# A change to a kernel

A Trainium2 kernel in raw Bass. Each change is traced through the code before it is run; then its result is given, and at the end why.

## The inputs

From the reference program:

~~~python
kernel_name = 'mk_xattn_ffn_d2_seqx_r8_d925c9'
~~~

The reference program's inputs, by name, type and shape:

~~~text
x: float32 [4, 512, 128]
ctx_1024: float32 [4, 77, 128]
L0_xattn_conv_w: float32 [4, 128, 128]
L0_xattn_conv_b: float32 [128]
L0_ffn_routing_W: float32 [8, 128]
L0_ffn_expert_bias: float32 [8]
L0_ffn_sW1: float32 [128, 64]
L0_ffn_sb1: float32 [64]
L0_ffn_sW2: float32 [64, 128]
L0_ffn_sb2: float32 [128]
L0_ffn_rW1: float32 [8, 128, 64]
L0_ffn_rb1: float32 [8, 64]
L0_ffn_rW2: float32 [8, 64, 128]
L0_ffn_rb2: float32 [8, 128]
L1_xattn_Wq: float32 [128, 128]
L1_xattn_bq: float32 [128]
L1_xattn_Wk: float32 [128, 128]
L1_xattn_bk: float32 [128]
L1_xattn_Wv: float32 [128, 128]
L1_xattn_bv: float32 [128]
L1_xattn_Wo: float32 [128, 128]
L1_xattn_bo: float32 [128]
L1_ffn_W_exp: float32 [128, 512]
L1_ffn_b_exp: float32 [512]
L1_ffn_up_weights: float32 [9, 256, 2, 2]
L1_ffn_up_bias: float32 [512]
L1_ffn_down_weights: float32 [9, 256, 2, 2]
L1_ffn_W_con: float32 [512, 128]
L1_ffn_b_con: float32 [128]
L1_ffn_down_bias: float32 [128]
~~~

## The kernel

This version passes the check below. Parts that the changes do not touch are left out, as marked.

~~~python
from contextlib import ExitStack
import concourse.bass as bass
from concourse import mybir
F32 = mybir.dt.float32
F32R = mybir.dt.float32r
BF16 = mybir.dt.bfloat16
ALU = mybir.AluOpType
ACT = mybir.ActivationFunctionType
AX = mybir.AxisListType
P = 128
EPS = 1e-5
def two_layer_block(nc, inp, out):
    x, ctx_in = inp["x"], inp["ctx_1024"]
    B, S, D = x.shape
    C = ctx_in.shape[1]
    NT = S // P
    RATE = inp["L0_xattn_conv_w"].shape[0]
    HALF = S // 2
    TC = (C - RATE) // RATE + 1
    E, HE = inp["L0_ffn_rb1"].shape
    NJ = E * HE // P
    HID = inp["L1_ffn_W_exp"].shape[1]
    NH = HID // P
    HEADS = 16
    HD = D // HEADS
    NG = D // 32
    HG = HEADS // NG
    SCALE = float(HD) ** -0.5
    NB = 3
    CUT1 = HALF - TC - P
    CUT3 = S - C - 3 * P
    CW = 96
    ctx = ExitStack()
    with ctx:
# ... lines 35 to 38 left out
        X = sb("X", [P, B, NT, D])
        XS = sb("XS", [P, B, NT, D])
        xc = sb("xc", [B * TC, RATE, D])
        xcn = sb("xcn", [B * TC, RATE, D])
        cpad = sb("cpad", [P, B, RATE, P])
        convw = sb("convw", [P, RATE, D])
        comp = sb("comp", [P, B, D])
        convb = sb("convb", [1, D])
        convm = sb("convm", [1, P])
        nrm = sb("nrm", [P, 2, NT, D])
# ... lines 49 to 57 left out
        cstat = sb("cstat", [B * TC, RATE, 6])
        cmv = sb("cmv", [B * TC, RATE, 2])
        cve = sb("cve", [B * TC, RATE])
        crs = sb("crs", [B * TC, RATE])
# ... lines 62 to 65 left out
        ident = sb("ident", [P, P])
        identb = sb("identb", [P, P], BF16)
        rows = sb("rows", [32, P])
        cols = sb("cols", [P, 32])
        w1 = sb("w1", [P, E * HE + HE])
        w2 = sb("w2", [P, NJ + 1, D])
        ebias = sb("ebias", [P, E])
        tri = sb("tri", [P, E, E])
        lg = sb("lg", [P, NT, E])
        nlg = sb("nlg", [P, NT, E])
        el = sb("el", [P, NT, E])
        sp = sb("sp", [P, NT, E])
        rt = sb("rt", [P, NT, E])
        top = sb("top", [P, NT, 8])
        roots = sb("roots", [P, NT, 2])
        beats = sb("beats", [P, NT, E, E])
        ties = sb("ties", [P, NT, E, E])
        rank = sb("rank", [P, NT, E])
        cnat = sb("cnat", [P, NT, CW])
        res = sb("res", [P, 2, NT, E])
        c24 = sb("c24", [P, NT, NB, E], BF16)
        cT24 = sb("cT24", [NB * E, S], BF16)
        sel8 = sb("sel8", [NB * E, E])
        sel = sb("sel", [NB * E, E, HE], BF16)
        sil = sb("sil", [P, NJ, S])
        g = sb("g", [P, 2, NJ + 1, S])
        wq = sb("wq", [P, D])
        wk = sb("wk", [P, D])
        wv = sb("wv", [P, D])
        wo = sb("wo", [P, D])
        bvb = sb("bvb", [P, D])
        bob = sb("bob", [P, D])
        bfin = sb("bfin", [P, D])
        bfin2 = sb("bfin2", [P, D])
        cx = sb("cx", [C, B, D])
        cxT = sb("cxT", [P, B * C])
        kf = sb("kf", [P, B * C])
        kh = sb("kh", [P, B * C], F32R)
        kl = sb("kl", [P, B * C], F32R)
        KR = sb("KR", [96, NG, B * C], F32R)
        hm = sb("hm", [96, HG])
        ones_p = sb("ones_p", [P, HG, C])
        KS = sb("KS", [P, NG, B, HG, C], F32R)
        VA = sb("VA", [C, B, HEADS, 32])
# ... lines 110 to 116 left out
        pe_ = sil[0:C, :, :]
# ... lines 118 to 120 left out
        an = sb("an", [P, NT, D])
# ... lines 122 to 128 left out
        MR = sb("MR", [P, 3, 2, NH, 8])
# ... lines 130 to 132 left out
        G0 = sb("G0", [P, 2, NH, P])
        G1 = sb("G1", [P, 2, NH, P])
        G2 = US[:, :, :, :].rearrange("p u t (v k) -> p u t v k", k=P)
        U = sb("U", [P, 2, NH, D + 2])
        V = sb("V", [P, 2, NH, D])
        wup = sb("wup", [P, HID])
        bup = sb("bup", [P, NH])
        ge = g
        bank = [ctx.enter_context(nc.psum_tensor(f"bank{i}", [P, S], F32)) for i in range(8)]
# ... lines 142 to 148 stand in the diff
        beats_ready a_ready cnat_z comb_ready combT_ps combT_ready hid_ps silu_done gate_ps gated y_ps x2_done
        cxT_ps cxT_ready k_ps kf_ready k_split KR_ready KS_ready KS_ones v_ps VA_z VA_ready
        q_ps qf_ready q_split a_ps max_done mx_z mx_ready mT_ps mT_ready
        s_ps exp_done pv_done us_ready ut_ps an_ready anT_ps aT_ready o_ps bo_added x3_done
        ones_ready M_ready mid_stored M_sorted MR_ready G_ready wexpT_ps bf_ps bf_ready wup_ps wup_ready bup_ready
        hid1_ps gelu_done y1_ps bfin_sum bfin_added x4_done stored""".split()
        s = {n: sem(n) for n in names}
# ... lines 156 to 160 left out
        R_RB1, R_SB1, R_BQ, R_BK, R_BE, R_UB, R_RW = 0, 4, 5, 6, 7, 11, 15
        NR = R_RW + E
# ... lines 163 to 168 left out
        def _(sp_):
            dma = sp_.dma_start
            def load_shifted(b0, b1):
                bs = slice(b0, b1)
                for t in range(2):
                    dma(XS[:, bs, t, :], x[bs, TC + P * t:TC + P * t + P, :].rearrange("b p d -> p b d")).then_inc(ld_xs[b0 > 0], 16)
                dma(XS[:, bs, 2, :], x[bs, HALF + C:HALF + C + P, :].rearrange("b p d -> p b d")).then_inc(ld_xs[b0 > 0], 16)
                dma(XS[0:CUT3, bs, 3, :], x[bs, HALF + C + P:S, :].rearrange("b p d -> p b d")).then_inc(ld_xs[b0 > 0], 16)
                dma(XS[CUT3:P, bs, 3, :], ctx_in[bs, :, :].rearrange("b p d -> p b d")).then_inc(ld_xs[b0 > 0], 16)
            def load_stream(b0, b1):
                dma(X[:, b0:b1, :, :].rearrange("p b t d -> p (b t) d"),
                    x[b0:b1].rearrange("b (t p) d -> p (b t) d", p=P)).then_inc(ld_x[b0 > 0], 16)
            def row(name):
                return inp[name].rearrange("(a d) -> a d", a=1)
            for b in range(B):
                dma(xc[TC * b:TC * b + TC, :, :],
                    x[b, HALF:HALF + TC * RATE, :].rearrange("(j r) d -> j r d", r=RATE)).then_inc(s["ld_xc"], 16)
            load_shifted(0, 1)
# ... lines 187 to 192 stand in the diff
                           (R_BE, inp["L1_ffn_b_exp"].rearrange("(a d) -> a d", d=P)),
                           (R_UB, inp["L1_ffn_up_bias"].rearrange("(a d) -> a d", d=P))):
# ... lines 195 to 204 stand in the diff
            dma(w2[HE + E:HE + E + 1, NJ, :], row("L0_ffn_sb2")).then_inc(s["ld_w2"], 16)
            W = [inp["L1_ffn_up_weights"], inp["L1_ffn_down_weights"]]
# ... lines 207 to 214 stand in the diff
                dma(BW[g64, 0, :, :, :].rearrange("g (m k) r c -> g m (k r c)", m=3),
                    W[u][0:3].rearrange("m (g k) r c -> g m (k r c)", k=4)).then_inc(s["ld_bw"], 16)
                dma(BW[g64, 2, :, :, :].rearrange("g n r c -> g n (r c)"),
                    W[u][6:9].rearrange("m (k g) r c -> g (m k) (r c)", k=4)).then_inc(s["ld_bw"], 16)
            sp_.wait_ge(s["bw_sorted"], 32)
            for u in range(2):
                dma(BW[64 * u:64 * u + 64, 1, :, :, :].rearrange("g n r c -> g n (r c)"),
# ... lines 222 to 228 stand in the diff
                r = slice(32 * gq, 32 * gq + 32)
                for at, src in ((0, kh), (32, kl), (64, kh)):
                    dma(KR[at:at + 32, gq, :].bitcast(F32), src[r, :].bitcast(F32)).then_inc(s["KR_ready"], 16)
            sp_.wait_ge(s["M_ready"], 1)
            dma(mid_dram.rearrange("i p j -> p i j"), Mo[:, 1, :, :]).then_inc(s["mid_stored"], 16)
            dma(mh_dram[0].rearrange("u (g i) j -> (u g) (i j)", i=8),
                Mo[:, 0, :, :].rearrange("p i j -> p (i j)")).then_inc(s["M_sorted"], 16)
            for u in range(2):
                dma(mh_dram[2, u].rearrange("(i g) j -> g i j", i=8), Mo[64 * u:64 * u + 64, 2, :, :]).then_inc(s["M_sorted"], 16)
            sp_.wait_ge(s["mid_stored"], 16)
            dma(mh_dram[1].rearrange("u (a i c) j -> (u a) i (c j)", a=8, i=8),
                mid_dram.rearrange("i (n c) j -> n i (c j)", c=8)).then_inc(s["M_sorted"], 16)
            sp_.wait_ge(s["M_sorted"], 16 * 4)
            for d in range(3):
                dma(MR[:, d, :, :, :].rearrange("p u t j -> p (u t) j"),
                    mh_dram[d].rearrange("u (t p) j -> p (u t) j", p=P)).then_inc(s["MR_ready"], 16)
            def stack_q(b, gq):
# ... lines 246 to 250 left out
                for at, src in ((0, qh), (32, qh), (64, ql)):
                    dma(QS[at:at + 32, u, gq, :].bitcast(F32), src[r, u, :].bitcast(F32)).then_inc(ld_Q[u][gq], 16)
            def stack_max(b):
# ... lines 254 to 257 left out
                for gq in range(NG):
                    dma(QS[96:128, u, gq, :].bitcast(F32), mT[32 * gq:32 * gq + 32, u, :].bitcast(F32)).then_inc(ld_M[u], 16)
# ... lines 260 to 270 left out
            for b in range(B):
                sp_.wait_ge(s["x4_done"], b + 1)
                dma(out[b].rearrange("(t p) d -> p t d", p=P), X[:, b, :, :]).then_inc(s["stored"], 16)
            sp_.wait_ge(s["stored"], 16 * B)
        @block.gpsimd
        def _(pool):
            gp = nc.gpsimd
            n = [0]
            def step(ins):
                n[0] += 1
                ins.then_inc(s["pool_step"], 1)
                pool.wait_ge(s["pool_step"], n[0])
            gp.memset(rows[:, :], 0.0).then_inc(s["rows_z"], 1)
            step(gp.memset(ident[:, :], 0.0))
            gp.affine_select(out=ident[:, :], in_=ident[:, :], compare_op=ALU.not_equal, fill=1.0, base=0,
                             pattern=[[-1, P]], channel_multiplier=1).then_inc(s["ident_ready"], 1)
            gp.memset(cpad[:, :, :, :], 0.0).then_inc(s["consts_ready"], 1)
# ... lines 288 to 297 left out
            step(gp.memset(convm[:, :], 0.0))
            step(gp.memset(convm[:, CUT1:P], 1.0))
            def shift_scales(b):
# ... lines 301 to 307 left out
                gp.tensor_tensor(srs[:, u, :], srs[:, u, :], raw[:, :], ALU.add).then_inc(s["s0_ready"], 1)
# ... lines 309 to 311 left out
            def count_beaten(b):
                pool.wait_ge(s["compared"], b + 1)
                step(gp.tensor_tensor(ties[:, :, :, :].rearrange("p t e f -> p t (e f)"),
                                      ties[:, :, :, :].rearrange("p t e f -> p t (e f)"),
                                      tri[:, :, :].rearrange("p e f -> p (e f)").unsqueeze(1).broadcast_to((P, NT, E * E)), ALU.mult))
                gp.tensor_tensor(beats[:, :, :, :].rearrange("p t e f -> p (t e f)"),
                                 beats[:, :, :, :].rearrange("p t e f -> p (t e f)"),
                                 ties[:, :, :, :].rearrange("p t e f -> p (t e f)"), ALU.add).then_inc(s["beats_ready"], 1)
            def roots_of(b):
                pool.wait_ge(s["sp_ready"], b + 1)
                gp.tensor_tensor(roots[:, :, :], top[:, :, 0:2], phalf[:, :, :], ALU.pow).then_inc(s["a_ready"], 1)
            pool.wait_ge(s["conv_ve"], 1)
            gp.tensor_tensor(crs[:, :], cve[:, :], mhalf[0:B * TC, :], ALU.pow).then_inc(s["conv_rstd"], 1)
            shift_scales(0)
            step(gp.memset(tri[:, :, :], 1.0))
            gp.affine_select(out=tri[:, :, :], in_=tri[:, :, :], compare_op=ALU.is_gt, fill=0.0, base=0,
# ... lines 328 to 333 stand in the diff
                if m == 0:
                    pool.wait_ge(s["ld_bw"], 16 * 6)
                lo = 2 ** m
                hi = 4 // lo
                src, dst = m % 2, 1 - m % 2
                for d in range(3):
                    Mi = M[:, src, d, :, :].rearrange("p i (h c l) -> p i h c l", c=2, l=lo)
                    Wm = BW[:, d, m::3, :, :] if d == 1 else BW[:, d, 4 * m:4 * m + 4, :, :]
                    for r in range(2):
                        for c, t_ in ((0, pa), (1, pb)):
                            w_ = Wm[:, :, r, c].rearrange("p (h l) -> p h l", l=lo).unsqueeze(1).broadcast_to((P, 8, hi, lo))
# ... lines 345 to 347 left out
                for d in range(3):
                    Mn = M[:, dst, d, :, :].rearrange("p i (h c l) -> p i h c l", c=2, l=lo)
                    for r in range(2):
                        a_ = pa[:, r, d, :].rearrange("p (i h l) -> p i h l", i=8, l=lo)
                        b_ = pb[:, r, d, :].rearrange("p (i h l) -> p i h l", i=8, l=lo)
                        last = gp.tensor_tensor(Mn[:, :, :, r, :], a_, b_, ALU.add)
# ... lines 354 to 360 left out
            def head_keys(gqs):
                pool.wait_ge(s["KR_ready"], 16 * 3 * NG)
                pool.wait_ge(s["masks_ready"], 1)
                for gq in gqs:
                    for b in range(B):
                        gp.tensor_tensor(KS[0:96, gq, b, :, :],
                                         KR[:, gq, C * b:C * b + C].bitcast(F32).unsqueeze(1).broadcast_to((96, HG, C)),
                                         hm[:, :].unsqueeze(2).broadcast_to((96, HG, C)), ALU.mult).then_inc(s["KS_ready"], 1)
            def digit_matrix(u, d):
                for t in range(NH):
                    if d == 0:
                        last = gp.tensor_tensor(G0[:, u, t, :].rearrange("p (k j) -> p k j", j=8),
                                                MR[:, 0, u, t, :].unsqueeze(1).broadcast_to((P, 16, 8)),
                                                mk0[:, :].unsqueeze(2).broadcast_to((P, 16, 8)), ALU.mult)
                    elif d == 1:
                        for b6 in range(2):
                            last = gp.tensor_tensor(G1[:, u, t, 64 * b6:64 * b6 + 64].rearrange("p (j k) -> p j k", k=8),
                                                    MR[:, 1, u, t, :].unsqueeze(2).broadcast_to((P, 8, 8)),
                                                    mk1[:, b6, :].unsqueeze(1).broadcast_to((P, 8, 8)), ALU.mult)
                    else:
                        last = gp.tensor_tensor(G2[:, u, t, :, :].rearrange("p v (c k) -> p (v c) k", k=64),
                                                MR[:, 2, u, t, :].unsqueeze(2).broadcast_to((P, 8, 64)),
                                                mk2[:, :].unsqueeze(1).broadcast_to((P, 8, 64)), ALU.mult)
                last.then_inc(s["G_ready"], 1)
            def add_row(b, k, row_, done):
                pool.wait_ge(s["ln_nrm"], k)
                gp.tensor_tensor(X[:, b, :, :], X[:, b, :, :], row_[:, :].unsqueeze(1).broadcast_to((P, NT, D)),
                                 ALU.add).then_inc(s[done], 1)
            for b in range(B):
# ... lines 390 to 401 left out
                if b == 1:
                    block_stage(1)
                    step(gp.memset(ones_p[96:128, :, :], 0.0))
                    for at in (0, HG):
                        last = gp.affine_select(out=ones_p[96:128, :, :], in_=ones_p[96:128, :, :], compare_op=ALU.not_equal,
                                                fill=1.0, base=-at, pattern=[[-1, HG], [0, C]], channel_multiplier=1)
                        if at == 0:
# ... lines 409 to 416 stand in the diff
                    head_keys((0,))
                    gp.memset(mx[:, :, :, :].bitcast(F32), 0.0).then_inc(s["mx_z"], 1)
            head_keys((1, 2, 3))
            pool.wait_ge(s["MR_ready"], 16 * 3)
            digit_matrix(0, 0)
            rstd_of(B + 1)
# ... lines 423 to 429 stand in the diff
            add_row(1, B + 2, bob, "bo_added")
            gp.tensor_tensor(bfin[:, :], bfin[:, :], bfin2[:, :], ALU.add).then_inc(s["bfin_sum"], 1)
            for b in range(2, B):
                rstd_of(B + b)
                add_row(b, B + b + 1, bob, "bo_added")
            pool.wait_ge(s["bfin_sum"], 1)
            for b in range(B):
                rstd_of(2 * B + b)
                add_row(b, 2 * B + b + 1, bfin, "bfin_added")
        @block.scalar
        def _(act_):
            sc = nc.scalar
            n = [0]
            def step(ins):
                n[0] += 1
                ins.then_inc(s["act_step"], 1)
                act_.wait_ge(s["act_step"], n[0])
            def copy_nT(k):
                act_.wait_ge(s["tp_ps"], k + 1)
                sc.copy(nT[:, k % 2, :], bank[T_BANK(k)][:, :]).then_inc(s["nT_ready"], 1)
            def copy_q(b):
                act_.wait_ge(s["q_ps"], b + 1)
                if b >= 1:
                    act_.wait_ge(s["q_split"], b)
                sc.activation(qf[:, :], bank[min(b, 1)][:, :], ACT.Identity, bias=cols[:, R_BQ:R_BQ + 1]).then_inc(s["qf_ready"], 1)
            sc.preload_act_table_set("natural_log_exp_and_others")
            act_.wait_ge(s["conv_tp"], 1)
            act_.wait_ge(s["consts_ready"], 1)
            sc.copy(cpad[:, :, :, CUT1:P].rearrange("p b r j -> p r b j"),
# ... lines 459 to 464 stand in the diff
                    sc.preload_act_table_set("natural_log_exp_and_others")
                act_.wait_ge(s["lg_ready"], b + 1)
# ... lines 467 to 472 stand in the diff
                    hb = bank[2 + ((NJ + 1) * b + j) % 2]
                    if j < NJ:
                        if b >= 1:
                            act_.wait_ge(s["gated"], NJ * (b - 1) + j + 1)
                        sc.activation(sil[:, j, :], hb[:, :], ACT.Silu,
                                      bias=cols[:, R_RB1 + j:R_RB1 + j + 1]).then_inc(s["silu_done"], 1)
                    else:
                        if b >= 2:
                            act_.wait_ge(s["y_ps"], b - 1)
                        sc.activation(g[0:HE, b % 2, NJ, :], hb[0:HE, :], ACT.Silu,
                                      bias=cols[0:HE, R_SB1:R_SB1 + 1]).then_inc(s["silu_done"], 1)
# ... lines 484 to 495 stand in the diff
                        last = sc.copy(KS[96:128, gq, :, :, :].rearrange("p b i c -> p b (i c)"),
                                       ones_p[96:128, :, :].rearrange("p i c -> p (i c)").unsqueeze(1).broadcast_to((32, B, HG * C)))
                    last.then_inc(s["KS_ones"], 1)
            copy_q(0)
            act_.wait_ge(s["wexpT_ps"], 1)
            sc.copy(U[:, 0, :, 0:D], bank[7][:, :].rearrange("p (t d) -> p t d", t=NH))
            sc.copy(U[:, 0, :, D:D + 2], cols[:, R_BE:R_BE + NH].unsqueeze(2).broadcast_to((P, NH, 2))).then_inc(s["bf_ready"], 1)
            def copy_butterfly(c):
                k, part = divmod(c, 3)
                act_.wait_ge(s["bf_ps"], c + 1)
                if part < 2:
                    sc.copy(U[:, (k + 1) % 2, 2 * part:2 * part + 2, :],
                            bank[4 + 3 * part][:, 0:2 * (D + 2)].rearrange("p (t d) -> p t d", t=2)).then_inc(s["bf_ready"], 1)
                else:
                    sc.copy(V[:, (k + 1) % 2, :, :], bank[5][:, :].rearrange("p (t d) -> p t d", t=NH)).then_inc(s["bf_ready"], 1)
            def weights_of(h):
                act_.wait_ge(s["s_ps"], h + 1)
                if h >= 4:
                    act_.wait_ge(s["pv_done"], h - 3)
                sc.activation(pe_[:, h % 4, :], bank[4 + h % 2][0:C, :], ACT.Exp, scale=SCALE).then_inc(s["exp_done"], 1)
            def copy_values(q):
                act_.wait_ge(s["pv_done"], HG * (q + 1))
                if q >= 2 * NG:
                    act_.wait_ge(s["ut_ps"], NT * (q // NG - 1))
                sc.copy(US[:, q // NG % 2, q % NG, :], bank[6 + q % 2][:, :]).then_inc(s["us_ready"], 1)
            bf = [0]
            for b in range(-1, B):
                for i in range(HEADS):
# ... lines 524 to 536 left out
                    if i == 10 and b + 1 < B:
                        act_.wait_ge(s["mT_ps"], b + 2)
                        if b >= 1:
                            act_.wait_ge(ld_M[(b + 1) % 2], 16 * NG * ((b + 1) // 2))
                        sc.copy(mT[:, (b + 1) % 2, :], bank[0][:, :]).then_inc(s["mT_ready"], 1)
                    if i == 15 and b >= 1:
                        act_.wait_ge(s["anT_ps"], b)
                        sc.copy(aT[:, (b - 1) % 2, :], bank[0][:, :]).then_inc(s["aT_ready"], 1)
                if b == -1:
# ... lines 546 to 548 left out
                    act_.wait_ge(s["wup_ps"], 1)
                    sc.copy(wup[:, :], bank[7][:, :]).then_inc(s["wup_ready"], 1)
            copy_values(NG * B - 1)
            def gelu(k):
                act_.wait_ge(s["hid1_ps"], k + 1)
                if k == 0:
                    act_.wait_ge(s["bup_ready"], 1)
                b, j = divmod(k, NH)
                if b >= 2:
                    act_.wait_ge(s["y1_ps"], b - 1)
                sc.activation(ge[:, b % 2, j, :], bank[2 + k % 2][:, :], ACT.Gelu, bias=bup[:, j:j + 1]).then_inc(s["gelu_done"], 1)
            copy_nT(2 * B)
            for j in range(NH):
                gelu(j)
            act_.wait_ge(s["anT_ps"], B)
            sc.copy(aT[:, (B - 1) % 2, :], bank[0][:, :]).then_inc(s["aT_ready"], 1)
            for b in range(1, B):
                copy_nT(2 * B + b)
                for j in range(NH):
                    gelu(NH * b + j)
        @block.vector
        def _(dve):
            v = nc.vector
            n = [0]
            def step(ins):
                n[0] += 1
                ins.then_inc(s["dve_step"], 1)
                dve.wait_ge(s["dve_step"], n[0])
            def moments(src, st, mv_, ve_, ready):
# ... lines 578 to 583 left out
                v.tensor_scalar(ve_, mv_[:, :, 1], EPS, None, ALU.add).then_inc(s[ready], 1)
# ... lines 585 to 589 left out
            def shift_add(b):
# ... lines 591 to 596 left out
                step(v.tensor_tensor(X[:, b, :, :], X[:, b, :, :], XS[:, b, :, :], ALU.add))
                if b == 0:
                    dve.wait_ge(s["conv_ps"], 1)
                    v.tensor_tensor(X[:, 0, 1, :], X[:, 0, 1, :], bank[4][:, 0:D], ALU.add).then_inc(s["x1_done"], 1)
                else:
                    v.tensor_tensor(X[:, b, 1, :], X[:, b, 1, :], comp[:, b, :], ALU.add).then_inc(s["x1_done"], 1)
# ... lines 603 to 613 left out
            def normalise(b, k):
                stream_moments(b, k)
                scale_rows(b, k)
            def logits(b):
                dve.wait_ge(s["logits_ps"], b + 1)
                if b == 0:
                    dve.wait_ge(s["ld_rows"], 16 * 8)
                else:
                    dve.wait_ge(s["beats_ready"], b)
                step(v.tensor_tensor(lg[:, :, :], bank[0][:, 0:NT * E].rearrange("p (t e) -> p t e", e=E),
                                     ebias[:, :].unsqueeze(1).broadcast_to((P, NT, E)), ALU.add))
                v.scalar_tensor_tensor(out=nlg[:, :, :], in0=lg[:, :, :], scalar=-1.0, in1=lg[:, :, :],
                                       op0=ALU.mult, op1=ALU.min).then_inc(s["lg_ready"], 1)
                other = lg[:, :, :].unsqueeze(2).broadcast_to((P, NT, E, E))
                own = lg[:, :, :].unsqueeze(3).broadcast_to((P, NT, E, E))
                v.tensor_tensor(beats[:, :, :, :], other, own, ALU.is_gt)
                v.tensor_tensor(ties[:, :, :, :], other, own, ALU.is_equal).then_inc(s["compared"], 1)
            def softplus(b):
                dve.wait_ge(s["ln_ready"], b + 1)
                v.scalar_tensor_tensor(out=sp[:, :, :], in0=lg[:, :, :], scalar=0.0, in1=rt[:, :, :],
                                       op0=ALU.max, op1=ALU.add)
                step(v.tensor_scalar(res[:, 0, :, :], el[:, :, :], 1.0, -1.0, ALU.add, ALU.add))
                step(v.tensor_tensor(res[:, 1, :, :], el[:, :, :], res[:, 0, :, :], ALU.subtract))
                step(v.tensor_tensor(sp[:, :, :], sp[:, :, :], res[:, 1, :, :], ALU.add))
# ... lines 638 to 642 left out
            def combine(b):
                dve.wait_ge(s["beats_ready"], b + 1)
                step(v.tensor_reduce(rank[:, :, :], beats[:, :, :, :], axis=AX.X, op=ALU.add))
# ... lines 646 to 650 left out
                comb = cnat[:, :, HE:HE + E]
                for r in range(2):
                    last = v.scalar_tensor_tensor(out=res[:, r, :, :], in0=rank[:, :, :], scalar=float(r),
                                                  in1=roots[:, :, r:r + 1].broadcast_to((P, NT, E)), op0=ALU.is_equal, op1=ALU.mult)
                step(last)
                step(v.tensor_tensor(comb, res[:, 0, :, :], res[:, 1, :, :], ALU.add))
# ... lines 657 to 660 left out
            def gate(b):
                for j in range(NJ):
                    dve.wait_ge(s["gate_ps"], NJ * b + j + 1)
                    dve.wait_ge(s["silu_done"], (NJ + 1) * b + j + 1)
# ... lines 665 to 667 left out
            def add_to_stream(b, src, done):
                v.tensor_tensor(X[:, b, :, :].rearrange("p t d -> p (t d)"), X[:, b, :, :].rearrange("p t d -> p (t d)"),
                                src[:, :], ALU.add).then_inc(s[done], 1)
# ... lines 671 to 674 left out
            v.tensor_copy(identb[:, :], ident[:, :])
            v.tensor_reduce(mk0[:, :], ident[:, :].rearrange("p (k j) -> p k j", j=8), axis=AX.X, op=ALU.add)
            v.tensor_reduce(mk1[:, :, :], ident[:, :].rearrange("p (b j k) -> p b k j", b=2, k=8), axis=AX.X, op=ALU.add)
            v.tensor_tensor(mk2[:, :], ident[:, 0:64], ident[:, 64:128], ALU.add)
            v.tensor_reduce(hm[:, :], ident[0:96, :].rearrange("p (b i d) -> p i b d", b=NG, d=HD), axis=AX.XY, op=ALU.add)
            step(v.tensor_reduce(sel8[:, :], ident[0:NB * E, 0:NB * E].rearrange("p (s e) -> p e s", s=NB), axis=AX.X, op=ALU.add))
            v.tensor_copy(sel[:, :, :], sel8[:, :].unsqueeze(2).broadcast_to((NB * E, E, HE))).then_inc(s["masks_ready"], 1)
            dve.wait_ge(s["ld_xc"], 16 * B)
# ... lines 683 to 685 left out
            for r in range(RATE):
# ... lines 687 to 689 left out
            normalise(0, 0)
            shift_moments(1)
            dve.wait_ge(s["conv_ps"], B)
            step(v.tensor_copy(comp[:, 1:B, :].rearrange("p b d -> p (b d)"), bank[6][:, D:B * D]))
            for b in range(B):
                logits(b)
                if b + 1 < B:
                    shift_add(b + 1)
                else:
                    dve.wait_ge(s["x2_done"], 1)
                stream_moments((b + 1) % B, b + 1)
                softplus(b)
                scale_rows((b + 1) % B, b + 1)
# ... lines 703 to 723 stand in the diff
                if b >= 2:
                    for gq in range(NG):
                        dve.wait_ge(ld_Q[u][gq], 48 * (b // 2))
                step(v.tensor_copy(qh[:, u, :], qf[:, :]))
                v.tensor_tensor(ql[:, u, :], qf[:, :], qh[:, u, :].bitcast(F32), ALU.subtract).then_inc(s["q_split"], 1)
            def maximum(b, k):
                gq, t = divmod(k, NT)
                k = NT * NG * b + k
                dve.wait_ge(s["a_ps"], k + 1)
                v.tensor_reduce(nm[:, t, HG * gq:HG * gq + HG], bank[2 + k % 2][:, 0:HG * C].rearrange("p (i c) -> p i c", i=HG),
# ... lines 734 to 743 left out
            def divide(b, t):
# ... lines 745 to 748 left out
                step(v.reciprocal(rec[:, t % 2, :], pt[:, :, HD]))
                v.tensor_tensor(an[:, t, :].rearrange("p (h d) -> p h d", d=HD), pt[:, :, 0:HD],
                                rec[:, t % 2, :].unsqueeze(2).broadcast_to((P, HEADS, HD)), ALU.mult).then_inc(s["an_ready"], 1)
            def add_o(b):
                dve.wait_ge(s["o_ps"], b + 1)
                dve.wait_ge(s["bo_added"], b + 1)
                add_to_stream(b, bank[1], "x3_done")
            split_q(0)
            dve.wait_ge(s["x2_done"], 2)
            normalise(1, B + 1)
            add_y(B - 1)
            for b in range(-1, B):
# ... lines 761 to 771 left out
                if b == -1:
                    dve.wait_ge(s["bf_ready"], 1 + 8)
                    v.tensor_tensor(bup[:, :], U[:, 1, :, D], cols[:, R_UB:R_UB + NH], ALU.add).then_inc(s["bup_ready"], 1)
                if b + 3 < B:
                    dve.wait_ge(s["x2_done"], b + 4)
                    normalise(b + 3, B + b + 3)
                if b == B - 1:
                    dve.wait_ge(s["x3_done"], 1)
                    normalise(0, 2 * B)
                if b >= 1:
                    divide(b - 1, 2)
                    divide(b - 1, 3)
                    add_o(b - 1)
            for t in range(NT):
                divide(B - 1, t)
            dve.wait_ge(s["x3_done"], 2)
# ... lines 788 to 802 stand in the diff
                last = tp(bank[5][:, r * B * TC:(r + 1) * B * TC], xcn[:, r, :], ident[0:B * TC, 0:B * TC])
# ... lines 804 to 817 stand in the diff
                    last = tp(bank[T_BANK(k)][:, P * t:P * t + P], nrm[:, k % 2, t, :], ident[:, :])
                last.then_inc(s["tp_ps"], 1)
            def route(b):
                pe.wait_ge(s["nT_ready"], b + 1)
                if b == 0:
                    pe.wait_ge(s["cols_ready"], 1)
                for t in range(NT):
                    last = mm(bank[0][:, E * t:E * t + E], nT[:, b % 2, P * t:P * t + P], cols[:, R_RW:R_RW + E], start=True, stop=True)
                last.then_inc(s["logits_ps"], 1)
# ... lines 827 to 841 stand in the diff
                        transposed_rows(b + 1)
                    k = (NJ + 1) * b + j
                    m = P if j < NJ else HE
                    if j >= 2:
                        pe.wait_ge(s["silu_done"], k - 1)
                    mm(bank[2 + k % 2][0:m, :], w1[:, P * j:P * j + m], nT[:, u, :], start=True, stop=True).then_inc(s["hid_ps"], 1)
                pe.wait_ge(s["comb_ready"], b + 1)
                if b == 0:
                    pe.wait_ge(s["masks_ready"], 1)
                    pe.wait_ge(s["x1_done"], 2)
                else:
                    pe.wait_ge(s["x2_done"], b)
                for t in range(NT):
# ... lines 855 to 890 stand in the diff
                for t in range(NT):
                    for j in [NJ] + list(range(NJ)):
                        kk = P if j < NJ else HE + E + 1
                        if t == 0 and j < NJ:
                            pe.wait_ge(s["gated"], NJ * b + j + 1)
                        last = mm(bank[6][:, P * t:P * t + P], g[0:kk, u, j, P * t:P * t + P], w2[0:kk, j, :],
                                  start=(j == NJ), stop=(j == NJ - 1))
                last.then_inc(s["y_ps"], 1)
            def butterfly(c):
# ... lines 900 to 903 left out
                if part == 2:
                    pe.wait_ge(s["G_ready"], 2 * k + 2)
                    if k == 0:
                        pe.wait_ge(s["ld_wcon"], 16)
# ... lines 908 to 911 left out
                w, o = (D + 2, bank[4 + 3 * part]) if up else (D, bank[5])
                for i, t in enumerate((2 * part, 2 * part + 1) if up else range(NH)):
                    for t_ in (range(NH) if d == 2 else (t,)):
                        m = G2[:, 1 - up, t_, t, :] if d == 2 else (G0, G1)[d][:, 1 - up, t, :]
                        last = mm(o[:, w * i:w * i + w], m, src[:, t_, :], start=(t_ == 0 or d < 2), stop=(t_ == NH - 1 or d < 2))
                last.then_inc(s["bf_ps"], 1)
            def score(b, k):
                gq, t = divmod(k, NT)
                u = b % 2
                if k == 0 and b == 0:
                    pe.wait_ge(s["silu_done"], (NJ + 1) * B)
# ... lines 923 to 928 left out
                mm(bank[2 + k % 2][:, 0:HG * C], QS[0:96, u, gq, P * t:P * t + P],
                   KS[0:96, gq, b, :, :].rearrange("p i c -> p (i c)"), start=True, stop=True).then_inc(s["a_ps"], 1)
            def shifted_score(h):
# ... lines 932 to 941 left out
                mm(bank[4 + h % 2][0:C, :], KS[:, gq, b, i % HG, :], QS[:, b % 2, gq, :], start=True, stop=True).then_inc(s["s_ps"], 1)
            def weighted(h):
# ... lines 944 to 948 left out
                mm(bank[6 + q % 2][at:at + 32, :], VA[:, b, i, :], pe_[:, h % 4, :], start=True, stop=True).then_inc(s["pv_done"], 1)
            def rows_of_values(b, t):
# ... lines 951 to 953 left out
                if t == 1 and b:
                    pe.wait_ge(s["x3_done"], b)
# ... lines 956 to 959 left out
                for gq in range(NG):
                    last = tp(bank[UT_BANKS[t]][:, P * gq:P * gq + P], US[:, b % 2, gq, P * t:P * t + P], ident[:, :])
                last.then_inc(s["ut_ps"], 1)
            def attended(b):
                pe.wait_ge(s["an_ready"], NT * (b + 1))
                for t in range(NT):
                    last = tp(bank[0][:, P * t:P * t + P], an[:, t, :], ident[:, :])
                last.then_inc(s["anT_ps"], 1)
            def project(b):
                pe.wait_ge(s["aT_ready"], b + 1)
                for t in range(NT):
                    last = mm(bank[1][:, P * t:P * t + P], aT[:, b % 2, P * t:P * t + P], wo[:, :], start=True, stop=True)
                last.then_inc(s["o_ps"], 1)
            def maxima_by_rows(b):
# ... lines 974 to 976 left out
                for t in range(NT):
                    last = tp(bank[0][:, P * t:P * t + P], mx[:, t, :, :].bitcast(F32).rearrange("p q c -> p (q c)"), ident[:, :])
                last.then_inc(s["mT_ps"], 1)
            bf = [0]
            for b in range(-1, B):
# ... lines 982 to 1011 left out
                if b == -1:
# ... lines 1013 to 1016 left out
                    for t in range(NH):
                        last = tp(bank[7][:, P * t:P * t + P], U[:, 1, t, 0:D], ident[:, :])
# ... lines 1019 to 1021 left out
            def expand(k):
                b, j = divmod(k, NH)
                pe.wait_ge(s["nT_ready"], 2 * B + b + 1)
                if k >= 2:
                    pe.wait_ge(s["gelu_done"], k - 1)
                mm(bank[2 + k % 2][:, :], wup[:, P * j:P * j + P], nT[:, b % 2, :], start=True, stop=True).then_inc(s["hid1_ps"], 1)
# ... lines 1028 to 1037 left out
            project(B - 1)
            transposed_rows(2 * B + 1)
            for b in range(B):
                if b:
                    for j in range(NH):
                        expand(NH * b + j)
                    if b + 1 < B:
# ... lines 1045 to 1054 stand in the diff
    import numpy as np
    import concourse.bacc as bacc
    from concourse.bass_utils import run_bass_kernel_spmd
    nc = bacc.Bacc("TRN2", target_bir_lowering=False, num_devices=1)
    arrays, aps = {}, {}
    for name, a in inputs.items():
        a = np.ascontiguousarray(a)
# ... lines 1062 to 1068 left out
~~~

## The check

Each version is built for the chip and then run in the instruction-level simulator with its race detector on. The run must end, and the outputs must be finite and agree with the reference within bounds. A version can fail by a data race, a semaphore race, a deadlock, NaN or inf, wrong values, a read of memory that it has not written, or a refusal by the build. The simulator fills memory that was never written with NaN and refuses most reads of bytes that still belong to an earlier tile. The race detector takes semaphore waits and drains, with what follows from them, as order. Queue order serves between TensorE's matmuls and transposes, except in the row-tile case below; on another engine it does not order a compute instruction's write after an earlier compute instruction's read, whatever the distance. It also counts as data races, when nothing orders them, two engines on one PSUM bank and 32-partition quadrant, reads included; two matmuls from different row tiles of one tiling mode into one bank and quadrant; and two Pool instructions in which different Q7 cores both read or both write the same 16 partitions, the cores being counted from each operand's start partition. A wait on an engine's compute instruction covers its earlier compute instructions. Most reads of SBUF or PSUM bytes last written under another tensor's name are refused, padding included.

## Change 1, to the kernel above

~~~diff
--- before.py
+++ after.py
@@ -142,7 +142,7 @@
         bw_dram = nc.dram_tensor("bw_dram", (2, 4, 24, 32), F32, kind="Internal").ap()
         mid_dram = nc.dram_tensor("mid_dram", (8, P, 8), F32, kind="Internal").ap()
         mh_dram = nc.dram_tensor("mh_dram", (3, 2, HID, 8), F32, kind="Internal").ap()
-        names = """ld_xc ld_conv ld_rows ld_w1 ld_w2 ld_bc ld_cx ld_wa ld_wexp ld_wcon bw_sorted ld_bw
+        names = """ld_xc ld_conv ld_rows ld_w1 ld_w2 ld_bc ld_cx ld_wa ld_wk ld_wv ld_wexp ld_wcon bw_sorted ld_bw
         rows_z ident_ready consts_ready masks_ready cols_ps cols_ready pool_step dve_step act_step
         conv_ve conv_rstd conv_nrm conv_tp conv_T conv_ps s0_ve s0_ready x1_done
         ve_ready rstd_ready ln_nrm tp_ps nT_ready logits_ps lg_ready compared ln_ready sp_ready
@@ -187,6 +187,7 @@
             load_stream(0, 1)
             dma(convw[:, :, :], inp["L0_xattn_conv_w"].rearrange("r i o -> i r o")).then_inc(s["ld_conv"], 16)
             dma(convb[:, :], row("L0_xattn_conv_b")).then_inc(s["ld_conv"], 16)
+            dma(cx[:, :, :], ctx_in.rearrange("b c d -> c b d")).then_inc(s["ld_cx"], 16)
             sp_.wait_ge(s["rows_z"], 1)
             for r, src in ((R_RW, inp["L0_ffn_routing_W"]), (R_RB1, inp["L0_ffn_rb1"].rearrange("(j e) h -> j (e h)", j=NJ)),
                            (R_BQ, row("L1_xattn_bq")), (R_BK, row("L1_xattn_bk")),
@@ -195,10 +196,13 @@
                 dma(rows[r:r + src.shape[0], :], src).then_inc(s["ld_rows"], 16)
             dma(rows[R_SB1:R_SB1 + 1, 0:HE], row("L0_ffn_sb1")).then_inc(s["ld_rows"], 16)
             dma(ebias[:, :], row("L0_ffn_expert_bias").broadcast_to((P, E))).then_inc(s["ld_rows"], 16)
+            dma(w1[:, 0:E * HE].rearrange("p (e h) -> p e h", e=E), inp["L0_ffn_rW1"].rearrange("e d h -> d e h")).then_inc(s["ld_w1"], 16)
+            dma(w1[:, E * HE:], inp["L0_ffn_sW1"]).then_inc(s["ld_w1"], 16)
+            dma(wk[:, :], inp["L1_xattn_Wk"]).then_inc(s["ld_wk"], 16)
             load_shifted(1, B)
             load_stream(1, B)
-            dma(w1[:, 0:E * HE].rearrange("p (e h) -> p e h", e=E), inp["L0_ffn_rW1"].rearrange("e d h -> d e h")).then_inc(s["ld_w1"], 16)
-            dma(w1[:, E * HE:], inp["L0_ffn_sW1"]).then_inc(s["ld_w1"], 16)
+            dma(wv[:, :], inp["L1_xattn_Wv"]).then_inc(s["ld_wv"], 16)
+            dma(bvb[:, :], row("L1_xattn_bv").broadcast_to((P, D))).then_inc(s["ld_wv"], 16)
             dma(w2[:, 0:NJ, :], inp["L0_ffn_rW2"].rearrange("e h d -> (e h) d").rearrange("(j p) d -> p j d", p=P)).then_inc(s["ld_w2"], 16)
             dma(w2[0:HE, NJ, :], inp["L0_ffn_sW2"]).then_inc(s["ld_w2"], 16)
             dma(w2[HE:HE + E, NJ, :], inp["L0_ffn_rb2"]).then_inc(s["ld_w2"], 16)
@@ -207,8 +211,7 @@
             for u in range(2):
                 dma(bw_dram[u].rearrange("k n f -> n k f"),
                     W[u][3:6].rearrange("m (a k c) r s -> (m a) k (c r s)", a=8, k=4)).then_inc(s["bw_sorted"], 16)
-            dma(cx[:, :, :], ctx_in.rearrange("b c d -> c b d")).then_inc(s["ld_cx"], 16)
-            for t, n in ((wq, "Wq"), (wk, "Wk"), (wv, "Wv"), (wo, "Wo")):
+            for t, n in ((wq, "Wq"), (wo, "Wo")):
                 dma(t[:, :], inp["L1_xattn_" + n]).then_inc(s["ld_wa"], 16)
             for u in range(2):
                 g64 = slice(64 * u, 64 * u + 64)
@@ -222,7 +225,7 @@
                     bw_dram[u].rearrange("k n f -> (k n f)").rearrange("(n g f) -> g n f", g=64, f=4)).then_inc(s["ld_bw"], 16)
             dma(wexp[:, :], inp["L1_ffn_W_exp"]).then_inc(s["ld_wexp"], 16)
             dma(V[:, 0, :, :], inp["L1_ffn_W_con"].rearrange("(t p) d -> p t d", p=P)).then_inc(s["ld_wcon"], 16)
-            for t, n in ((bvb, "L1_xattn_bv"), (bob, "L1_xattn_bo"), (bfin, "L1_ffn_b_con"), (bfin2, "L1_ffn_down_bias")):
+            for t, n in ((bob, "L1_xattn_bo"), (bfin, "L1_ffn_b_con"), (bfin2, "L1_ffn_down_bias")):
                 dma(t[:, :], row(n).broadcast_to((P, D))).then_inc(s["ld_bc"], 16)
             sp_.wait_ge(s["k_split"], 1)
             for gq in range(NG):
@@ -328,6 +331,8 @@
                              pattern=[[1, E], [-1, E]], channel_multiplier=0)
             step(gp.memset(cnat[:, :, :], 0.0))
             gp.memset(cnat[:, :, HE + E:HE + E + 1], 1.0).then_inc(s["cnat_z"], 1)
+            step(gp.memset(VA[:, :, :, :], 0.0))
+            gp.memset(VA[:, :, :, HD:HD + 1], 1.0).then_inc(s["VA_z"], 1)
             rstd_of(0)
             shift_scales(1)
             def block_stage(m):
@@ -409,8 +414,6 @@
                             step(last)
                     last.then_inc(s["ones_ready"], 1)
                     pool.wait_ge(s["ones_ready"], 1)
-                    step(gp.memset(VA[:, :, :, :], 0.0))
-                    gp.memset(VA[:, :, :, HD:HD + 1], 1.0).then_inc(s["VA_z"], 1)
                 if b == 2:
                     block_stage(2)
                     blocks_out()
@@ -423,7 +426,7 @@
             digit_matrix(1, 2)
             digit_matrix(0, 1)
             digit_matrix(1, 1)
-            pool.wait_ge(s["ld_bc"], 64)
+            pool.wait_ge(s["ld_bc"], 48)
             add_row(0, B + 1, bob, "bo_added")
             digit_matrix(0, 2)
             digit_matrix(1, 0)
@@ -459,6 +462,8 @@
                     bank[5][:, 0:RATE * B * TC].rearrange("p (r b j) -> p r b j", r=RATE, b=B)).then_inc(s["conv_T"], 1)
             act_.wait_ge(s["cols_ps"], 1)
             sc.copy(cols[:, 0:NR], bank[7][:, 0:NR]).then_inc(s["cols_ready"], 1)
+            act_.wait_ge(s["cxT_ps"], 1)
+            sc.copy(cxT[:, :], bank[5][:, 0:B * C]).then_inc(s["cxT_ready"], 1)
             copy_nT(0)
             for b in range(B):
                 if b:
@@ -467,6 +472,9 @@
                 step(sc.activation(el[:, :, :], nlg[:, :, :], ACT.Exp))
                 sc.activation(rt[:, :, :], el[:, :, :], ACT.Ln, bias=1.0).then_inc(s["ln_ready"], 1)
                 for j in range(NJ + 1):
+                    if b == 0 and j == 2:
+                        act_.wait_ge(s["k_ps"], 1)
+                        sc.activation(kf[:, :], bank[7][:, 0:B * C], ACT.Identity, bias=cols[:, R_BK:R_BK + 1]).then_inc(s["kf_ready"], 1)
                     if j == NJ:
                         copy_nT(b + 1)
                     act_.wait_ge(s["hid_ps"], (NJ + 1) * b + j + 1)
@@ -484,12 +492,6 @@
                 act_.wait_ge(s["combT_ps"], b + 1)
                 sc.copy(cT24[:, :], bank[6][0:NB * E, 0:S // 2].bitcast(BF16))
                 sc.copy(g[HE:HE + E + 1, b % 2, NJ, :], bank[1][HE:HE + E + 1, :]).then_inc(s["combT_ready"], 1)
-                if b == 1:
-                    act_.wait_ge(s["cxT_ps"], 1)
-                    sc.copy(cxT[:, :], bank[7][:, 0:B * C]).then_inc(s["cxT_ready"], 1)
-                if b == 1:
-                    act_.wait_ge(s["k_ps"], 1)
-                    sc.activation(kf[:, :], bank[7][:, 0:B * C], ACT.Identity, bias=cols[:, R_BK:R_BK + 1]).then_inc(s["kf_ready"], 1)
                 if b >= 2:
                     act_.wait_ge(s["ones_ready"], 1)
                     for gq in (2 * b - 4, 2 * b - 3):
@@ -703,21 +705,21 @@
                 if b >= 1:
                     add_y(b - 1)
                 combine(b)
+                if b == 0:
+                    dve.wait_ge(s["v_ps"], 1)
+                    dve.wait_ge(s["ld_wv"], 32)
+                    dve.wait_ge(s["VA_z"], 1)
+                    for b_ in range(B):
+                        last = v.tensor_tensor(VA[:, b_, :, 0:HD], bank[5][0:C, D * b_:D * b_ + D].rearrange("p (h d) -> p h d", d=HD),
+                                               bvb[0:C, :].rearrange("p (h d) -> p h d", d=HD), ALU.add)
+                    last.then_inc(s["VA_ready"], 1)
                 if b + 2 < B:
                     shift_moments(b + 2)
                 gate(b)
-                if b == 1:
+                if b == 0:
                     dve.wait_ge(s["kf_ready"], 1)
                     step(v.tensor_copy(kh[:, :], kf[:, :]))
                     v.tensor_tensor(kl[:, :], kf[:, :], kh[:, :].bitcast(F32), ALU.subtract).then_inc(s["k_split"], 1)
-                if b == 2:
-                    dve.wait_ge(s["v_ps"], 1)
-                    dve.wait_ge(s["ld_bc"], 64)
-                    dve.wait_ge(s["VA_z"], 1)
-                    for b_ in range(B):
-                        last = v.tensor_tensor(VA[:, b_, :, 0:HD], bank[7][0:C, D * b_:D * b_ + D].rearrange("p (h d) -> p h d", d=HD),
-                                               bvb[0:C, :].rearrange("p (h d) -> p h d", d=HD), ALU.add)
-                    last.then_inc(s["VA_ready"], 1)
             def split_q(b):
                 u = b % 2
                 dve.wait_ge(s["qf_ready"], b + 1)
@@ -788,15 +790,20 @@
             normalise(1, 2 * B + 1)
             add_o(B - 1)
             for b in range(B):
-                if 1 <= b < B - 1:
-                    dve.wait_ge(s["x3_done"], b + 2)
-                    normalise(b + 1, 2 * B + b + 1)
+                if b + 2 < B:
+                    dve.wait_ge(s["x3_done"], b + 3)
+                    normalise(b + 2, 2 * B + b + 2)
                 dve.wait_ge(s["y1_ps"], b + 1)
                 dve.wait_ge(s["bfin_added"], b + 1)
                 add_to_stream(b, bank[6 + b % 2], "x4_done")
         @block.tensor
         def _(pe):
             mm, tp = nc.tensor.matmul, nc.tensor.transpose
+            def compress(b):
+                cb = bank[6 if b else 4]
+                for r in range(RATE):
+                    mm(cb[:, P * b:P * b + P], cpad[:, b, r, :], convw[:, r, :], start=(r == 0), stop=False)
+                mm(cb[:, P * b:P * b + P], convm[:, :], convb[:, :], start=False, stop=True).then_inc(s["conv_ps"], 1)
             pe.wait_ge(s["ident_ready"], 1)
             pe.wait_ge(s["conv_nrm"], 1)
             for r in range(RATE):
@@ -804,14 +811,15 @@
             last.then_inc(s["conv_tp"], 1)
             pe.wait_ge(s["ld_conv"], 32)
             pe.wait_ge(s["conv_T"], 1)
-            for b in range(B):
-                cb = bank[6 if b else 4]
-                for r in range(RATE):
-                    mm(cb[:, P * b:P * b + P], cpad[:, b, r, :], convw[:, r, :], start=(r == 0), stop=False)
-                mm(cb[:, P * b:P * b + P], convm[:, :], convb[:, :], start=False, stop=True).then_inc(s["conv_ps"], 1)
-                if b == 0:
-                    pe.wait_ge(s["ld_rows"], 16 * 8)
-                    tp(bank[7][:, 0:NR], rows[0:NR, :], ident[0:NR, 0:NR]).then_inc(s["cols_ps"], 1)
+            compress(0)
+            pe.wait_ge(s["ld_rows"], 16 * 8)
+            tp(bank[7][:, 0:NR], rows[0:NR, :], ident[0:NR, 0:NR]).then_inc(s["cols_ps"], 1)
+            pe.wait_ge(s["ld_cx"], 16)
+            for b_ in range(B):
+                last = tp(bank[5][:, C * b_:C * b_ + C], cx[:, b_, :], ident[0:C, 0:C])
+            last.then_inc(s["cxT_ps"], 1)
+            compress(1)
+            compress(2)
             def transposed_rows(k):
                 pe.wait_ge(s["ln_nrm"], k + 1)
                 for t in range(NT):
@@ -827,15 +835,25 @@
             def query(b):
                 pe.wait_ge(s["nT_ready"], B + b + 1)
                 if b == 0:
-                    pe.wait_ge(s["ld_wa"], 64)
+                    pe.wait_ge(s["ld_wa"], 32)
                 mm(bank[min(b, 1)][:, :], wq[:, :], nT[:, (B + b) % 2, :], start=True, stop=True).then_inc(s["q_ps"], 1)
             transposed_rows(0)
+            compress(3)
             route(0)
             for b in range(B):
                 u = b % 2
                 if b == 0:
                     pe.wait_ge(s["ld_w1"], 32)
                 for j in range(NJ + 1):
+                    if b == 0 and j == 2:
+                        pe.wait_ge(s["ld_wk"], 16)
+                        pe.wait_ge(s["cxT_ready"], 1)
+                        mm(bank[7][:, 0:B * C], wk[:, :], cxT[:, :], start=True, stop=True).then_inc(s["k_ps"], 1)
+                    if b == 0 and j == NJ:
+                        pe.wait_ge(s["ld_wv"], 16)
+                        for b_ in range(B):
+                            last = mm(bank[5][0:C, D * b_:D * b_ + D], cxT[:, C * b_:C * b_ + C], wv[:, :], start=True, stop=True)
+                        last.then_inc(s["v_ps"], 1)
                     if j == NJ:
                         if b >= 1:
                             pe.wait_ge(s["compared"], b + 1)
@@ -855,36 +873,24 @@
                     tp(bank[1][0:CW, P * t:P * t + P], cnat[:, t, :], ident[:, :])
                     last = tp(bank[6][0:NB * E, P // 2 * t:P // 2 * t + P // 2].bitcast(BF16), c24[:, t, :, :].rearrange("p s e -> p (s e)"), identb[:, :])
                 last.then_inc(s["combT_ps"], 1)
-                if b == 1:
-                    pe.wait_ge(s["ld_cx"], 16)
-                    pe.wait_ge(s["ld_wa"], 64)
-                    for b_ in range(B):
-                        last = tp(bank[7][:, C * b_:C * b_ + C], cx[:, b_, :], ident[0:C, 0:C])
-                    last.then_inc(s["cxT_ps"], 1)
                 if b + 1 < B:
                     route(b + 1)
                 else:
                     query(0)
                 pe.wait_ge(s["combT_ready"], b + 1)
+                if b == 0:
+                    pe.wait_ge(s["VA_ready"], 1)
                 for j in range(NJ):
                     if j >= 2:
                         pe.wait_ge(s["silu_done"], (NJ + 1) * (b + 1))
                     mm(bank[GATE_BANKS[j]][:, :], sel[:, 2 * j:2 * j + 2, :].rearrange("p e h -> p (e h)"), cT24[:, :],
                        start=True, stop=True).then_inc(s["gate_ps"], 1)
-                if b == 2:
+                if b == 1:
+                    pe.wait_ge(s["ld_wexp"], 16)
                     pe.wait_ge(s["kf_ready"], 1)
-                    for b_ in range(B):
-                        last = mm(bank[7][0:C, D * b_:D * b_ + D], cxT[:, C * b_:C * b_ + C], wv[:, :], start=True, stop=True)
-                    last.then_inc(s["v_ps"], 1)
-                if b == 3:
-                    pe.wait_ge(s["ld_wexp"], 16)
-                    pe.wait_ge(s["VA_ready"], 1)
                     for t in range(NH):
                         last = tp(bank[7][:, P * t:P * t + P], wexp[:, P * t:P * t + P], ident[:, :])
                     last.then_inc(s["wexpT_ps"], 1)
-                if b == 1:
-                    pe.wait_ge(s["cxT_ready"], 1)
-                    mm(bank[7][:, 0:B * C], wk[:, :], cxT[:, :], start=True, stop=True).then_inc(s["k_ps"], 1)
                 if b == 0:
                     pe.wait_ge(s["ld_w2"], 64)
                 pe.wait_ge(s["silu_done"], (NJ + 1) * (b + 1))
@@ -1045,10 +1051,10 @@
                         transposed_rows(2 * B + b + 1)
                 if b >= 2:
                     pe.wait_ge(s["x4_done"], b - 1)
-                for j in range(NH):
-                    pe.wait_ge(s["gelu_done"], NH * b + j + 1)
                 for t in range(NT):
                     for j in range(NH):
+                        if t == 0:
+                            pe.wait_ge(s["gelu_done"], NH * b + j + 1)
                         last = mm(bank[6 + b % 2][:, P * t:P * t + P], ge[:, b % 2, j, P * t:P * t + P], V[:, 1, j, :], start=(j == 0), stop=(j == NH - 1))
                 last.then_inc(s["y1_ps"], 1)
 def kernel(**inputs):
~~~

### Trace

1. Hunks in order.
- Names: adds semaphores `ld_wk` and `ld_wv`.
- SP: the `cx` load moves up; `w1` moves before `load_shifted(1, B)`; `wk` loads on `ld_wk`; `wv` and `bvb` both load on `ld_wv`.
- SP: the `ld_wa` loop keeps `wq` and `wo`; the `ld_bc` loop loses `bvb`.
- Pool: the `VA` memsets move before `rstd_of(0)`; the `ld_bc` wait goes from 64 to 48.
- ACT: the `cxT` copy moves before `copy_nT(0)` and reads bank 5 instead of 7; the `kf` activation moves to b=0, j=2.
- DVE: the `VA` addition moves after `combine(0)` and reads bank 5; the `kh`/`kl` split moves to b=0; the tail normalises b+2 instead of b+1.
- PE: `compress` becomes a helper, called for 0, 1, 2, and for 3 after `transposed_rows(0)`; the cxT transposes go to bank 5, keys to bank 7 at b=0, j=2, values to bank 5 at b=0, j=NJ, wexpT to bank 7 at b=1; `query` waits for 32; gelu waits move into t=0.

2. Constants. `compress(3)` and the wait `conv_ps, B` fit B=4. `R_RB1, R_SB1 = 0, 4` gives NJ=4. A bank is `[P, S]` F32, which is 2 KiB with S=512, and D=128. Values fill `D * b_` up to 512 columns, one bank, legal.

3. DMA counts. `ld_wa` has 2 loads = 32, and `query(0)` waits for 32. `ld_bc` has bob, bfin and bfin2 = 48, and Pool waits for 48. `ld_rows` still has 8 increments. `ld_wk` has one load, waited at 16. All of these are complete totals.

4. `ld_wv` has two loads issued back to back:
`dma(wv[:, :], inp["L1_xattn_Wv"]).then_inc(s["ld_wv"], 16)`
`dma(bvb[:, :], row("L1_xattn_bv").broadcast_to((P, D))).then_inc(s["ld_wv"], 16)`
DVE waits `ld_wv, 32`, the whole total. PE waits `pe.wait_ge(s["ld_wv"], 16)` before the matmuls that read `wv`. Does 16 mean that `wv` landed? SP places no wait between the two DMAs, so both can be in flight. The Trainium skill, in its DMA page, says that completion is not FIFO per issuing engine and that two DMAs in flight sharing one semaphore can meet a threshold before the first has landed. Example: bvb's engines give 10 and wv's give 6; the semaphore reads 16 with ten of wv's engines still writing. Or all 16 come from bvb.

5. Does another wait close this? Before the v matmuls PE has waited on `ld_cx`, `ld_w1`, `ld_wk`, `cxT_ready`, `silu_done` and others. None of them follows from wv's completion. SP's first printed later wait is `sp_.wait_ge(s["bw_sorted"], 32)`, on other DMAs and after both issues. The first PE wait touching `ld_wv` is this one. DVE's wait for 32 comes after `v_ps`, so it is too late for PE's read. The suspicion stays open: the wait for 16 can be met by either DMA's increments, and the read of `wv` is unordered with its write.

6. cxT in bank 5. Its previous content, the conv transposes, is read by the ACT copy carrying `conv_T`. PE waits `conv_T` before `compress(0)`, so the transposes come after that read. ACT reads bank 5 after `cxT_ps`. The values overwrite bank 5 at b=0, j=4, after PE's `cxT_ready` wait at j=2. That closes the write after read.

7. Bank 7. The `cols` copy on ACT comes before the cxT copy, whose `cxT_ready` PE waits for before the key matmul. `kf` reads bank 7; wexpT at b=1 waits `kf_ready`. `cols` is complete at PE by `cols_ready` in `route`, and ACT wrote it itself before `kf`, with the round trip through PE (`route(0)` waits `cols_ready`, later `k_ps`) in between. That closes.

8. Values in bank 5 are read by DVE after `v_ps` and before `VA_ready`. PE waits `VA_ready` before any b=0 gate matmul. `GATE_BANKS` and `T_BANK` are not printed, so whether `transposed_rows(1)`, issued right after the v matmuls, uses bank 5 cannot be settled; nothing is based on it.

9. Is there a cycle at b=0? PE at j=2 needs `cxT_ready`, which ACT gives before `copy_nT(0)`, needing only `cxT_ps`, itself needing `ld_cx`. ACT at j=2 waits `k_ps`, which PE issues before hidden j=2. DVE after `combine(0)` waits `v_ps`, issued at j=4 before `transposed_rows(1)`; PE's silu waits before it need `lg_ready`, given earlier by DVE, and `hid_ps`, given earlier by PE. `VA_z` comes from Pool before `rstd_of(0)`, so Pool has passed it. `kf_ready` is given before DVE finishes `gate(0)`. No cycle appears in the printed lines.

10. `compress(3)`. DVE waits `conv_ps, B` only after `normalise(0, 0)`, which yields the `ln_nrm` that `transposed_rows(0)` needs. PE then issues `compress(3)`, giving conv_ps = 4. The columns of compress 1, 2 and 3 in bank 6 are 128 to 511, matching `bank[6][:, D:B*D]`. Each group finishes before the next starts, so clearing of written bits harms no open sum. Closed.

11. `VA`. The Pool memset to zero is under `step`, then the ones carry `VA_z`; DVE writes columns 0:HD after `VA_z`. bvb is covered by DVE's full 32. Closed.

12. Tail. b=0 gives `normalise(2, 2B+2)`, b=1 gives `normalise(3, 2B+3)`, b=2 and 3 give none; with 0 and 1 earlier, each runs once. The x3 waits of 3 and 4 are met by `add_o`, the last before the loop. PE at b=0 does not call `transposed_rows` there if the printed `if b:` holds; at b=1 it needs ln_nrm 2B+3, given by DVE's b=0 trip. Waiting `gelu_done` per j at t=0 covers every later t. Closed.

13. Ranking. The one fault found is the partial wait `ld_wv, 16` on a semaphore that two unordered DMAs raise. It stands on every schedule as a wait that different increments can meet; stale `wv` data is its consequence, and a data race on `wv` is the nearest other label. Forecast: the race detector should refuse the version for a semaphore race on `ld_wv`.

Verdict before the run: it fails with a semaphore race (chance of passing: 8 in 100).

### Result

The version failed with a semaphore race.

~~~text
SemaphoreRace: PE (I-1844) waits for semaphore $109 ld_wv >= 16, which can be met by SP (I-83) (incremented it to 16) and also by SP (I-84) (incremented it to 32): on hardware the wait may pass after either.
~~~

## Trying a fix

Step 4 found this: the PE wait for `ld_wv` >= 16 (I-1844) can be met by either SP load, I-83 or I-84, apparently `wv` and `bvb`. The repair can make PE wait for the full 32, as DVE already does; no semaphore or load has to move.

~~~diff
--- before.py
+++ after.py
@@ -851,5 +851,5 @@
                         mm(bank[7][:, 0:B * C], wk[:, :], cxT[:, :], start=True, stop=True).then_inc(s["k_ps"], 1)
                     if b == 0 and j == NJ:
-                        pe.wait_ge(s["ld_wv"], 16)
+                        pe.wait_ge(s["ld_wv"], 32)
                         for b_ in range(B):
                             last = mm(bank[5][0:C, D * b_:D * b_ + D], cxT[:, C * b_:C * b_ + C], wv[:, :], start=True, stop=True)
~~~

Only two loads raise `ld_wv`, so 32 needs both and no subset of increments can meet the wait. SP issues `bvb` directly after `wv`, with no wait between, so the larger count adds no cycle. The load counts checked in step 3 are full totals. What remains is a second fault that the refusal hid, above all bank 5 between the value matmuls and `transposed_rows(1)`, since `T_BANK` and `GATE_BANKS` are not printed. Chance of passing: 84 in 100.

The patched version passed the check.

The run confirms that the wait for 32 removes the race and that no further fault stops the simulator's check; the patched version was not run on a chip. The patch cures the fault. Its price is that PE's value matmuls also wait for `bvb`, which only DVE reads. Giving `bvb` a semaphore of its own, with a DVE wait on it, would keep PE's wait at 16. No run tested that.

## Why change 1 failed

The deciding rule is in the Trainium skill's DMA page: two DMAs in flight that share one semaphore can fill an intermediate count before the first has landed. In the passing kernel, `wv` was one of four loads on `ld_wa`, and PE waited for 64, their full total, before the cxT transposes at b == 1. That covered the value matmuls at b == 2.

On a chip. The failing version would be exposed too, since the matmuls could read `wv` before it lands. It was not run on a chip.

The trace in hindsight. Steps 4 and 5 decided it, and they hold. Step 8 left open whether `transposed_rows(1)` uses bank 5, since the lines that define `GATE_BANKS` and `T_BANK` are left out. The pass of the patched version shows no fault there, nor a cycle of the kind that step 9 looked for, in the simulator only. The trace named no second fault.

To carry over. When loads are regrouped onto a new semaphore, add up every DMA that increments it and compare each wait with that total. A consumer that needs only the first of several DMAs in flight cannot wait for a partial count. A count below the total is safe only where each increment that it leaves out is ordered after the wait, or after the increments that the wait counts.
